# Causal attention with graph layers, then two sliding-window transformer layers

A Trainium2 kernel in Tile, and a series of changes to it. Each change is traced through the code, then its result is given.

The first phase walks 16 head pairs: `project` builds split float32r Q and K and a float32 V, `scores` and `flip_blocks` produce transposed softmax blocks, and `layers` runs two graph layers on them one pair behind. The second phase cuts the work into 8 jobs of 4 tiles; `slot(s)` interleaves the generators `project2`, `turn`, `attend`, `attended2` and `stage_c`, each some slots behind the one before, and the last job's `stage_c` is split into two half-width calls. TensorE writes PSUM banks from the two-bank pools `psT`, `psM`, `pq` and `pl`; VectorE and ScalarE empty them into SBUF tiles, and GpSimd shares the elementwise work on SBUF. Tile supplies every semaphore and gives the slots of each tag in the order of first writes. The pools in `core` and `side` are closed before the second phase's pools take over their bytes.

## The inputs

The reference program's inputs, by name, type and shape:

~~~text
L0_attn_x: float32 [2, 1024, 128]
L0_attn_gamma_in: float32 [128]
L0_attn_Wq: float32 [128, 1024]
L0_attn_Wk: float32 [128, 1024]
L0_attn_Wv: float32 [128, 1024]
L0_attn_gnn_w: float32 [2, 64, 64]
L0_attn_gnn_b: float32 [2, 64]
L0_attn_lin_w: float32 [64, 64]
L0_attn_lin_b: float32 [64]
L0_attn_Wo: float32 [1024, 128]
L0_attn_gamma_out: float32 [128]
L0_ffn_wqkv: float32 [2, 128, 1536]
L0_ffn_q_scale: float32 [2, 64]
L0_ffn_k_scale: float32 [2, 64]
L0_ffn_wo: float32 [2, 512, 128]
L0_ffn_ln_g: float32 [2, 128]
L0_ffn_ln_b: float32 [2, 128]
L0_ffn_w1: float32 [2, 128, 682]
L0_ffn_b1: float32 [2, 682]
L0_ffn_w2: float32 [2, 341, 128]
L0_ffn_b2: float32 [2, 128]
~~~

## The kernel

This version passes the check below.

~~~python
from contextlib import ExitStack
import concourse.bass as bass
import concourse.tile as tile
from concourse import mybir
from concourse.masks import make_identity
from concourse._compat import with_exitstack
F32 = mybir.dt.float32
F32R = mybir.dt.float32r
I32 = mybir.dt.int32
AF = mybir.ActivationFunctionType
ALU = mybir.AluOpType
AX = mybir.AxisListType
PSUM = bass.MemoryType.PSUM
P = 128
B, N, DIM = 2, 1024, 128
NB = N // P
H1, D = 16, 64
NPAIR = H1 // 2
DEPTH, H2 = 2, 8
INNER = H2 * D
HID = 341
WINDOW = 64
CH = 4
NC_ = NB // CH
TC = CH * P
EPS = 1e-5
NEG = -1e30
HCH = [(0, 128), (128, 128), (256, HID - 256)]
@with_exitstack
def sandwich(
    ctx: ExitStack,
    tc: tile.TileContext,
    x,
    gamma_in,
    Wq,
    Wk,
    Wv,
    gnn_w,
    gnn_b,
    lin_w,
    lin_b,
    Wo,
    gamma_out,
    wqkv,
    q_scale,
    k_scale,
    wo,
    ln_g,
    ln_b,
    w1,
    b1,
    w2,
    b2,
    masks,
    rot,
    out,
):
    nc = tc.nc
    T = nc.tensor
    load = {"V": 0.0, "S": 0.0, "G": 0.0}
    class Counted:
        def __init__(self, eng, key, fixed, per):
            self.eng, self.key, self.fixed, self.per = eng, key, fixed, per
        def __getattr__(self, op):
            f = getattr(self.eng, op)
            def issue(*a, **k):
                o = a[1] if op == "tensor_reduce" else k.get("out", a[0] if a else None)
                per = self.per
                if self.key == "G" and op == "tensor_tensor":
                    per = 2.27
                load[self.key] += self.fixed + per * o.free_size()
                m = max(load.values()) - LEASH
                for e in load:
                    load[e] = max(load[e], m)
                return f(*a, **k)
            return issue
    LEASH = 4000.0
    V = Counted(nc.vector, "V", 100.0, 1.04)
    S = Counted(nc.scalar, "S", 160.0, 0.83)
    G = Counted(nc.gpsimd, "G", 65.0, 1.2)
    const = ctx.enter_context(tc.tile_pool(name="const", bufs=1))
    small = ctx.enter_context(tc.tile_pool(name="small", bufs=3))
    def evac(o, i):
        if load["S"] < load["V"]:
            S.copy(o, i)
        else:
            V.tensor_copy(o, i)
    def freer():
        return G if load["G"] < load["V"] else V
    def bank(pool, name, shape):
        return pool.tile(shape, F32, tag="b", name=name)
    def col(ap):
        return ap.rearrange("(p o) -> p o", o=1)
    def f32(ap):
        return ap.bitcast(F32)
    ident = const.tile([P, P], F32, name="ident")
    make_identity(nc, ident)
    mhalf = const.tile([P, NB], F32, name="mhalf")
    G.memset(mhalf, -0.5)
    xh = const.tile([P, N], F32R, name="xh")
    x1 = [
        const.tile([P, NB, DIM], F32, name="x1"),
        f32(xh).rearrange("p (t c) -> p t c", t=NB),
    ]
    X = [const.tile([P, NC_, TC + 2], F32, name=f"X{b}") for b in range(B)]
    lower, upper = slice(0, D), slice(D, P)
    last_table = [None]
    def act(*a, **k):
        i = S.activation(*a, **k).ins
        if last_table[0] is not None:
            tc.add_manual_dep(
                i,
                last_table[0].name,
                mybir.DependencyInfo(
                    mybir.DependencyClass.NoSync, mybir.DependencyReason.DATA
                ),
                reason="table order",
            )
        last_table[0] = i
    def rsqrt(y, x, tmp):
        V.tensor_scalar(tmp.bitcast(I32), x.bitcast(I32), 1, None, ALU.logical_shift_right)
        V.tensor_scalar(
            y.bitcast(I32), tmp.bitcast(I32), -1.0, float(0x5F3759DF), ALU.mult, ALU.add
        )
        for _ in range(3):
            V.tensor_tensor(tmp, y, y, ALU.mult)
            V.scalar_tensor_tensor(tmp, tmp, -0.5, x, ALU.mult, ALU.mult)
            V.scalar_tensor_tensor(y, tmp, 1.5, y, ALU.add, ALU.mult)
    def ln_stats(srcs, twice=False):
        n = len(srcs)
        st = small.tile([P, NB, 6], F32, name="st")
        mv = small.tile([P, NB, 2], F32, name="mv")
        for i, s in enumerate(srcs):
            V.bn_stats(st[:, i, :], s)
            V.bn_aggr(mv[:, i, :], st[:, i, :])
        va = small.tile([P, 3, NB], F32, name="va")
        k, e = (1.0 + EPS, EPS * EPS) if twice else (1.0, EPS)
        V.tensor_scalar(va[:, 0, :n], mv[:, :n, 1], k, e, ALU.mult, ALU.add)
        G.tensor_tensor(va[:, 1, :n], va[:, 0, :n], mhalf[:, :n], ALU.pow)
        return mv, va[:, 1]
    def scaled(dst, src, mv, rs, i):
        V.tensor_scalar(dst, src, mv[:, i, 0:1], rs[:, i : i + 1], ALU.subtract, ALU.mult)
    def ln(dsts, srcs, twice=False):
        mv, rs = ln_stats(srcs, twice)
        for i, (d, s) in enumerate(zip(dsts, srcs)):
            scaled(d, s, mv, rs, i)
    def blocks(t):
        return [t[:, i, :] for i in range(t.shape[1])]
    core, side = ExitStack(), ExitStack()
    def pool(stack, name, bufs, **k):
        return stack.enter_context(tc.tile_pool(name=name, bufs=bufs, reuse_waits="tile", **k))
    psT = pool(ctx, "psT", 2, space=PSUM)
    psM = pool(ctx, "psM", 2, space=PSUM)
    psS = pool(side, "psS", 2, space=PSUM, side="right")
    wp = pool(core, "wp", 1)
    p1 = pool(core, "p1", 1)
    xl = wp.tile([P, N], F32R, name="xl")
    p2 = pool(core, "p2", 2)
    p3 = pool(core, "p3", 3)
    heads = {i: pool(side, f"qk{i}", 1, side="right") for i in (2, 0, 1)}
    wj = pool(side, "wj", 1, side="right")
    px3 = pool(side, "px3", 3, side="right")
    lt = [pool(side, "lt0", 1, side="right"), pool(core, "lt1", 1)]
    vvs = [pool(side, "vv0", 1, side="right"), pool(core, "vv1", 1)]
    def normed(b, g):
        t = x1[0][:, g * 4 : g * 4 + 4, :]
        for h in (0, 2):
            r0 = g * 512 + h * P
            nc.sync.dma_start(
                t[:, h : h + 2, :],
                x[b, r0 : r0 + 2 * P].rearrange("(t p) c -> p t c", p=P),
            )
        yield
        mv, rs = ln_stats(blocks(t), twice=True)
        yield
        for i in range(4):
            scaled(t[:, i, :], t[:, i, :], mv, rs, i)
        yield
    start = [normed(0, g) for g in range(2)]
    next(start[0])
    g_in = wp.tile([P, 1], F32, name="g_in")
    nc.sync.dma_start(g_in, col(gamma_in))
    def weights(name, src, c0, n, k, bufs):
        st = wj.tile([P, n], F32, name=name + "s", bufs=bufs)
        hi = wj.tile([P, n], F32R, name=name + "h", bufs=bufs)
        lo = wj.tile([P, n], F32R, name=name + "l", bufs=bufs)
        nc.sync.dma_start(st, src[:, c0 : c0 + n])
        S.activation(hi, st, AF.Copy, scale=k)
        V.scalar_tensor_tensor(lo, st, k, f32(hi), ALU.mult, ALU.subtract)
        return hi, lo
    masks_sb = const.tile([P, 3, P], F32, name="masks_sb")
    gw = [wp.tile([P, P], F32, name=f"gw{l}") for l in range(2)]
    lw = wp.tile([P, P], F32, name="lw")
    gb = wp.tile([P, 2, D], F32, name="gb")
    lb = wp.tile([P, 1], F32, name="lb")
    wo_sb = wp.tile([P, NPAIR, DIM], F32, name="wo_sb")
    g_out = const.tile([P, DIM], F32, name="g_out")
    def load_rest():
        nc.sync.dma_start(masks_sb, masks)
        for l in range(2):
            nc.sync.dma_start(gb[:, l, :], gnn_b[l].partition_broadcast(P))
            nc.sync.dma_start(lb[l * D : (l + 1) * D, :], col(lin_b))
        for t, src in ((lw, lin_w), (gw[0], gnn_w[0]), (gw[1], gnn_w[1])):
            G.memset(t, 0.0)
            for e in range(2):
                nc.sync.dma_start(t[e * D : (e + 1) * D, e * D : (e + 1) * D], src)
        nc.sync.dma_start(wo_sb, Wo.rearrange("(h p) c -> p h c", p=P))
        nc.sync.dma_start(g_out, gamma_out.partition_broadcast(P))
    wo2 = wp.tile([P, NPAIR, DIM], F32, name="wo2_")
    y0 = wp.tile([P, 1], F32, name="y0")
    def out_weights():
        pt = bank(psT, "pt", [P, 4, P])
        T.transpose(pt[:, 0, :], lw, ident)
        lwT = wp.tile([P, P], F32, name="lwT")
        V.tensor_copy(lwT, pt[:, 0, :])
        for g in range(2):
            pw = bank(psM, "pm", [P, 4, P])
            T.matmul(
                pw.rearrange("p a b -> p (a b)"),
                lwT,
                wo_sb[:, g * 4 : g * 4 + 4, :].rearrange("p a b -> p (a b)"),
                start=True,
                stop=True,
            )
            V.tensor_copy(wo2[:, g * 4 : g * 4 + 4, :], pw)
        pw = bank(psM, "pm", [P, 512])
        for h in range(NPAIR):
            T.matmul(
                pw[:, 0:1], wo_sb[:, h, :], lb, start=h == 0, stop=h == NPAIR - 1
            )
        V.tensor_copy(y0, pw[:, 0:1])
    def turned(g):
        s = slice(g * 512, (g + 1) * 512)
        pt = bank(psT, "pt", [P, 4, P])
        for i in range(4):
            T.transpose(pt[:, i, :], x1[0][:, g * 4 + i, :], ident)
        flat = pt.rearrange("p a b -> p (a b)")
        S.activation(xh[:, s], flat, AF.Copy, scale=g_in)
        V.scalar_tensor_tensor(
            xl[:, s], flat, g_in, f32(xh[:, s]), ALU.mult, ALU.subtract
        )
    def tail(b, tile):
        for g in range(NB // 4):
            y = tile("yb")
            kept = x1[b][:, g * 4 : g * 4 + 4, :]
            t = tile("yx") if b else kept
            rows = slice(g * 512, g * 512 + 512)
            nc.sync.dma_start(t, x[b, rows].rearrange("(t p) c -> p t c", p=P))
            pt = bank(psT, "pt", [P, 4, P])
            for i in range(4):
                T.transpose(pt[:, i, :], X[b][:, g, i * P : (i + 1) * P], ident)
            mv, rs = ln_stats(blocks(pt))
            for i in range(4):
                scaled(y[:, i, :], pt[:, i, :], mv, rs, i)
            yield
            freer().tensor_tensor(
                y, y, g_out.unsqueeze(1).to_broadcast([P, 4, DIM]), ALU.mult
            )
            mv, rs = ln_stats(blocks(y))
            yield
            for i in range(4):
                scaled(y[:, i, :], y[:, i, :], mv, rs, i)
            freer().tensor_tensor(t, t, y, ALU.add)
            if b:
                nc.sync.dma_start(kept, t)
            yield
            mv, rs = ln_stats(blocks(t))
            yield
            for i in range(4):
                scaled(y[:, i, :], t[:, i, :], mv, rs, i)
            yield
            pt = bank(psT, "pt", [P, CH, P])
            for i in range(CH):
                T.transpose(pt[:, i, :], y[:, i, :], ident)
            flat = pt.rearrange("p a b -> p (a b)")
            S.copy(X[b][lower, g, 0:TC], flat[lower, :])
            V.tensor_copy(X[b][upper, g, 1 : TC + 1], flat[upper, :])
            if g == 0:
                G.memset(X[b][upper, 0, 0:1], 0.0)
            else:
                V.tensor_copy(X[b][upper, g, 0:1], X[b][upper, g - 1, TC : TC + 1])
            yield
    class Pair:
        pass
    def pos(jb, ib):
        return 8 * jb + ib if jb < 4 else (7 - jb) * 9 + ib + 1
    count = [0]
    vcur = [None]
    def project(b, hp):
        r = Pair()
        r.b, r.hp = b, hp
        k = b * NPAIR + hp
        r.Q, r.K1, r.K2 = (
            [heads[(2 * k + e) % 3].tile([P, N], F32R, name=nm_) for e in range(2)]
            for nm_ in ("Q", "Kh", "Kl")
        )
        r.LT = [lt[k % 2].tile([P, 36, P], F32, name=f"LT{e}") for e in range(2)]
        r.Z = p2.tile([P, NB, 2], F32, name="Z")
        r.A = p2.tile([P, NB, 2], F32, name="A")
        def qk(wi, c, hi, lo):
            own = [slice(e * D, (e + 1) * D) for e in range(2)]
            s = slice(c * 512, (c + 1) * 512)
            ps = bank(psM, "pm", [P, 512])
            T.matmul(ps, hi, xh[:, s], start=True, stop=False)
            T.matmul(ps, hi, xl[:, s], start=False, stop=False)
            T.matmul(ps, lo, xh[:, s], start=False, stop=True)
            for e in range(2):
                o, t = own[e], own[1 - e]
                if wi == 0:
                    S.copy(r.Q[e][o, s], ps[o, :])
                    V.tensor_tensor(
                        r.Q[e][t, s], ps[o, :], f32(r.Q[e][o, s]), ALU.subtract
                    )
                else:
                    S.copy(r.K1[e][o, s], ps[o, :])
                    V.tensor_tensor(
                        r.K2[e][o, s], ps[o, :], f32(r.K1[e][o, s]), ALU.subtract
                    )
                    nc.sync.dma_start(f32(r.K1[e][t, s]), f32(r.K1[e][o, s]))
                    nc.sync.dma_start(f32(r.K2[e][t, s]), f32(r.K2[e][o, s]))
        def steps():
            wq_ = weights("q", Wq, hp * P, P, D**-0.5, 1)
            wk_ = weights("k", Wk, hp * P, P, 1.0, 1)
            if hp % 2 == 0:
                hi, lo = weights("v", Wv, hp * P, 2 * P, 1.0, 1)
                vv = vcur[0] = vvs[k // 2 % 2].tile([P, NB, 2 * P], F32, name="vv")
            r.V = vcur[0][:, :, (hp % 2) * P : (hp % 2 + 1) * P]
            def values():
                for g in range(NB // 2):
                    if hp % 2 == 0:
                        pv = bank(psM, "pm", [P, 2, 2 * P])
                        for i in range(2):
                            rows = slice((g * 2 + i) * P, (g * 2 + i + 1) * P)
                            o = pv[:, i, :]
                            T.matmul(o, xh[:, rows], hi, start=True, stop=False)
                            T.matmul(o, xh[:, rows], lo, start=False, stop=False)
                            T.matmul(o, xl[:, rows], hi, start=False, stop=True)
                        evac(vv[:, g * 2 : g * 2 + 2, :], pv)
                    yield
            if k:
                yield from values()
            for c in range(2):
                qk(1, c, *wk_)
                yield
                qk(0, c, *wq_)
                yield
            if not k:
                yield from values()
        return r, steps()
    def scores(r, e, ib):
        w = (ib + 1) * P
        ps = bank(psS, "ps_s", [P, 2, 512])
        for c in range((w + 511) // 512):
            n = min(512, w - c * 512)
            s = slice(c * 512, c * 512 + n)
            lhs = r.Q[e][:, ib * P : w]
            T.matmul(ps[:, c, :n], lhs, r.K2[e][:, s], start=True, stop=False)
            T.matmul(ps[:, c, :n], lhs, r.K1[e][:, s], start=False, stop=True)
        flat = ps.rearrange("p a b -> p (a b)")
        dg = flat[:, ib * P : w]
        V.tensor_tensor(dg, dg, masks_sb[:, 2, :], ALU.add)
        nm = small.tile([P, 1], F32, name="nm")
        V.tensor_reduce(nm, flat[:, :w], AX.X, ALU.max, negate=True)
        ex = px3.tile([P, N], F32, name="ex", tag="ex")
        z = r.Z[:, ib, e : e + 1]
        act(ex[:, :w], flat[:, :w], AF.Exp, bias=nm, accum_out=z)
        V.reciprocal(z, z)
        freer().tensor_scalar(ex[:, :w], ex[:, :w], z, 1.0, ALU.mult, ALU.mult)
        return ex
    def flip_blocks(r, e, ib, ex):
        w = (ib + 1) * P
        junk = p1.tile([P, P], F32, name="junk")
        V.scalar_tensor_tensor(
            junk,
            ex[:, ib * P : w],
            1.0,
            ident,
            ALU.mult,
            ALU.mult,
            accum_out=r.A[:, ib, e : e + 1],
        )
        for j0 in range(0, ib + 1, 4):
            js = list(range(j0, min(j0 + 4, ib + 1)))
            if j0:
                js = js[::-1]
            n = len(js)
            pt = bank(psT, "pt", [P, 4, P])
            for i, j in enumerate(js):
                T.transpose(pt[:, i, :], ex[:, j * P : (j + 1) * P], ident)
            p0 = pos(js[0], ib)
            st = 8 if j0 == 0 else 9
            evac(r.LT[e][:, p0 : p0 + st * (n - 1) + 1 : st, :], pt[:, :n, :])
    def spread(r, c, F, pv, j0, j1):
        for jb in range(j0, j1):
            i0 = max(jb, 4 * c)
            o = (i0 - 4 * c) * P
            nb = 4 * c + 4 - i0
            for e in range(2):
                hd = slice(e * D, (e + 1) * D)
                q0 = pos(jb, i0)
                T.matmul(
                    pv[hd, o:],
                    F[:, jb, hd],
                    r.LT[e][:, q0 : q0 + nb, :],
                    start=jb == 0,
                    stop=jb == 4 * c + 3,
                )
            yield nb * 0.23
    def eh(t):
        return t.rearrange("p t (e d) -> p t e d", e=2)
    def graph(r, l, aggT, F, dst, c):
        s = slice(4 * c, 4 * c + 4)
        freer().tensor_tensor(
            eh(dst[:, s]),
            eh(F[:, s]),
            gb[:, l : l + 1, :].unsqueeze(1).to_broadcast([P, 4, 2, D]),
            ALU.add,
        )
        pg = bank(psM, "pm", [P, 4, P])
        for i in range(4):
            T.matmul(
                pg[:, i, :], aggT[:, i * P : (i + 1) * P], gw[l], start=True, stop=True
            )
        t = p2.tile([P, 4, P], F32, name="gt", bufs=1)
        V.tensor_tensor(
            eh(t), eh(pg), r.rdeg[:, s, :].unsqueeze(3).to_broadcast([P, 4, 2, D]), ALU.mult
        )
        freer().tensor_tensor(dst[:, s, :], dst[:, s, :], t, ALU.add)
    def self_loops(r, c):
        for e in range(2):
            p0, st = (0, 9) if c == 0 else (8, 8)
            d = r.LT[e][:, p0 : p0 + 3 * st + 1 : st, :]
            G.affine_select(
                out=d,
                in_=d,
                compare_op=ALU.not_equal,
                fill=1.0,
                base=0,
                pattern=[[0, 4], [-1, P]],
                channel_multiplier=1,
            )
    def layers(r, before):
        oma = p2.tile([P, NB, 2], F32, name="oma")
        r.rdeg = p2.tile([P, NB, 2], F32, name="rdeg")
        V.tensor_scalar(oma, r.A, -1.0, 1.0, ALU.mult, ALU.add)
        V.tensor_scalar(r.rdeg, oma, 1.0, None, ALU.add)
        V.reciprocal(r.rdeg, r.rdeg)
        r.oT = []
        r.f1 = p1.tile([P, NB, P], F32, name="f1")
        f0 = p1.tile([P, NB, P], F32, name="f0")
        def attended(c, pv):
            b4 = slice(4 * c, 4 * c + 4)
            oT = p3.tile([P, 512], F32, name="oT")
            r.oT.append(oT)
            evac(oT, pv)
            cv = p2.tile([P, 4, P], F32, name="cv", bufs=1)
            freer().tensor_tensor(
                eh(cv),
                eh(r.V[:, b4]),
                oma[:, b4].unsqueeze(3).to_broadcast([P, 4, 2, D]),
                ALU.mult,
            )
            self_loops(r, c)
            pt = bank(psT, "pt", [P, 4, P])
            for i in range(4):
                T.transpose(pt[:, i, :], cv[:, i, :], ident)
            aggT = p2.tile([P, 512], F32, name="aggT")
            V.tensor_tensor(aggT, pt.rearrange("p a b -> p (a b)"), oT, ALU.add)
            return aggT
        def gelu(t, c):
            act(t[:, 4 * c : 4 * c + 4], t[:, 4 * c : 4 * c + 4], AF.Gelu)
        pv = bank(psM, "pm", [P, 512])
        yield from spread(r, 0, r.V, pv, 0, 4)
        aggT = attended(0, pv)
        yield 0.45
        if before:
            b_graph, b_rest = before
            yield from b_graph()
        graph(r, 0, aggT, r.V, f0, 0)
        gelu(f0, 0)
        yield 0.48
        pv = bank(psM, "pm", [P, 512])
        yield from spread(r, 1, r.V, pv, 0, 3)
        if before:
            yield from b_rest()
        yield from spread(r, 1, r.V, pv, 3, 8)
        aggT = attended(1, pv)
        yield 0.45
        pv = bank(psM, "pm", [P, 512])
        yield from spread(r, 0, f0, pv, 0, 2)
        graph(r, 0, aggT, r.V, f0, 1)
        gelu(f0, 1)
        yield 0.48
        yield from spread(r, 0, f0, pv, 2, 4)
        aggT = p2.tile([P, 512], F32, name="aggT")
        evac(aggT, pv)
        pv = bank(psM, "pm", [P, 512])
        yield from spread(r, 1, f0, pv, 0, 2)
        graph(r, 1, aggT, f0, r.f1, 0)
        yield 0.48
        yield from spread(r, 1, f0, pv, 2, 8)
        aggT = p2.tile([P, 512], F32, name="aggT")
        evac(aggT, pv)
        def last_graph():
            graph(r, 1, aggT, f0, r.f1, 1)
            for c in range(2):
                gelu(r.f1, c)
            yield 0.48
        def rest():
            for c in range(2):
                s = slice(c * 512, (c + 1) * 512)
                pt = bank(psT, "pt", [P, 4, P])
                for i in range(4):
                    T.transpose(pt[:, i, :], r.f1[:, 4 * c + i, :], ident)
                fT = p2.tile([P, 512], F32, name="fT")
                evac(fT, pt.rearrange("p a b -> p (a b)"))
                yield 0.45
                py = bank(psM, "pm", [P, 512])
                T.matmul(py, wo_sb[:, r.hp, :], r.oT[c], start=True, stop=False)
                T.matmul(py, wo2[:, r.hp, :], fT, start=False, stop=True)
                y = X[r.b][:, c, 0:TC]
                if r.hp == 0:
                    S.activation(y, py, AF.Identity, bias=y0)
                else:
                    V.tensor_tensor(y, py, y, ALU.add)
                yield 1.7
        r.left = (last_graph, rest)
    class Layer:
        pass
    def load_layer(l, wp):
        w = Layer()
        w.tab = wp.tile([P, NB, 2, 2, D], F32, name="tab")
        nc.sync.dma_start(w.tab.rearrange("p t a w d -> p t (a w) d"), rot)
        w.qkv = [wp.tile([P, 3 * INNER], F32R, name=f"wqkv{i}{l}") for i in range(2)]
        for c in range(3):
            s = slice(c * INNER, (c + 1) * INNER)
            st = qfive.tile([P, INNER], F32, name="wst", tag="v")
            nc.sync.dma_start(st, wqkv[l, :, s])
            S.copy(w.qkv[0][:, s], st)
            V.tensor_tensor(w.qkv[1][:, s], st, f32(w.qkv[0][:, s]), ALU.subtract)
        qs = wp.tile([P, 2, D], F32, name="qs")
        nc.sync.dma_start(qs[:, 0, :], q_scale[l].partition_broadcast(P))
        nc.sync.dma_start(qs[:, 1, :], k_scale[l].partition_broadcast(P))
        h = D // 2
        for a, o, n in ((0, 0, D), (1, h, h)):
            for p in range(0, D, n):
                t = w.tab[:, :, a, :, p : p + n]
                sc = qs[:, :, (p + o) % D : (p + o) % D + n]
                freer().tensor_tensor(t, t, sc.unsqueeze(1).to_broadcast([P, NB, 2, n]), ALU.mult)
        w.wo = wp.tile([P, INNER // P, DIM], F32, name=f"wo{l}")
        nc.sync.dma_start(w.wo, wo[l].rearrange("(h p) c -> p h c", p=P))
        st1 = qfive.tile([P, 2, H2, D], F32, name="w1st", tag="raw", bufs=4)
        st1 = st1.rearrange("p w h d -> p (w h d)")[:, : 6 * P].rearrange(
            "p (a b c) -> p a b c", a=2, b=3
        )
        G.memset(st1[:, :, 2, HID - 2 * P :], 0.0)
        nc.sync.dma_start(
            st1.rearrange("p a b c -> p a (b c)")[:, :, 0:HID],
            w1[l].rearrange("p (a c) -> p a c", a=2),
        )
        lg = wp.tile([P, 1], F32, name="lg")
        lb = wp.tile([P, 1], F32, name="lb")
        nc.sync.dma_start(lg, col(ln_g[l]))
        nc.sync.dma_start(lb, col(ln_b[l]))
        w.w1 = [wp.tile([P, 2, 3, P], F32R, name=f"w1{i}{l}") for i in range(2)]
        S.activation(w.w1[0], st1, AF.Copy, scale=lg)
        V.scalar_tensor_tensor(w.w1[1], st1, lg, f32(w.w1[0]), ALU.mult, ALU.subtract)
        w.b1 = wp.tile([P, 2, 3], F32, name=f"b1{l}")
        G.memset(w.b1, 0.0)
        for g in range(2):
            for c, (o, m) in enumerate(HCH):
                nc.sync.dma_start(
                    w.b1[:m, g, c : c + 1], col(b1[l, g * HID + o : g * HID + o + m])
                )
        def bias():
            pb = bank(psM, "pm", [P, 512])
            for g in range(2):
                for c in range(3):
                    i = g * 3 + c
                    T.matmul(pb[:, i : i + 1], st1[:, g, c, :], lb, start=True, stop=True)
            bf = w.b1.rearrange("p a b -> p (a b)")
            V.tensor_tensor(bf, pb[:, 0:6], bf, ALU.add)
        w.bias = bias
        w.w2 = wp.tile([P, 3, DIM], F32, name=f"w2{l}")
        G.memset(w.w2[:, 2, :], 0.0)
        for c, (o, m) in enumerate(HCH):
            nc.sync.dma_start(w.w2[:m, c, :], w2[l, o : o + m, :])
        w.b2 = wp.tile([P, 1], F32, name=f"b2{l}")
        nc.sync.dma_start(w.b2, col(b2[l]))
        return w
    class Job:
        pass
    hd2 = D // 2
    def begin_a(j):
        j.hh = qrot.tile([P, TC], F32R, name="hh")
        j.hl = qrot.tile([P, TC], F32R, name="hl")
        S.copy(j.hh, j.X[:, 0:TC])
        V.tensor_tensor(j.hl, j.X[:, 0:TC], f32(j.hh), ALU.subtract)
        j.KT = kts[jobs.index(j) % 2].tile([P, 4, WINDOW + TC], F32, name="KT")
        j.v, j.vo, j.QT, j.raw, j.ss = [], [], [], [], []
    def project2(j, t):
        w, c = j.w, j.c
        cols = slice(t * P, (t + 1) * P)
        tb = c * CH + t
        def part(i):
            o = bank(pq, "ps_qkv", [P, INNER])
            s = slice(i * INNER, (i + 1) * INNER)
            T.matmul(o, j.hh[:, cols], w.qkv[0][:, s], start=True, stop=False)
            T.matmul(o, j.hh[:, cols], w.qkv[1][:, s], start=False, stop=False)
            T.matmul(o, j.hl[:, cols], w.qkv[0][:, s], start=False, stop=True)
            return o
        raw = qfive.tile([P, 2, H2, D], F32, name="raw", tag="raw", bufs=4)
        j.raw.append(raw)
        if t % 2 == 0:
            j.ss.append(small.tile([P, 3, 2, 2 * H2], F32, name="ss", bufs=4))
        ss = j.ss[t // 2]
        for i in range(2):
            ps = part(i)
            r = raw[:, i]
            S.copy(r.rearrange("p h d -> p (h d)"), ps)
            sq = qrot.tile([P, H2, D], F32, name="sq")
            S.activation(sq.rearrange("p h d -> p (h d)"), ps, AF.Square)
            V.tensor_reduce(ss[:, 0, t % 2, i * H2 : (i + 1) * H2], sq, AX.X, ALU.add)
            qb = qrot.tile([P, H2, D], F32, name="qb")
            for a, o in ((0, hd2), (hd2, 0)):
                V.tensor_tensor(
                    qb[:, :, a : a + hd2],
                    r[:, :, o : o + hd2],
                    w.tab[:, tb, 1, i, a : a + hd2].unsqueeze(1).to_broadcast([P, H2, hd2]),
                    ALU.mult,
                )
            freer().tensor_tensor(
                r, r, w.tab[:, tb, 0, i].unsqueeze(1).to_broadcast([P, H2, D]), ALU.mult
            )
            freer().tensor_tensor(r, r, qb, ALU.add)
            yield
        if t % 2:
            x, y, tmp = (ss[:, i].rearrange("p t h -> p (t h)") for i in range(3))
            V.tensor_scalar_max(x, x, 1e-24)
            rsqrt(y, x, tmp)
        ps = part(2)
        v = qfive.tile([P, INNER], F32, name="v", tag="v")
        vo = qfive.tile([P, INNER], F32, name="vo")
        evac(v, ps)
        if t == 0 and c == 0:
            G.memset(vo[:D, :], 0.0)
        else:
            before = j.v[-1] if t else j.prev.v[-1]
            nc.sync.dma_start(vo[:D, :], before[D:P, :])
        nc.sync.dma_start(vo[D:P, :], v[:D, :])
        j.v.append(v)
        j.vo.append(vo)
        yield
    def rn(j, t, i):
        return j.ss[t // 2][:, 1, t % 2, i * H2 : (i + 1) * H2]
    def turn(j, t):
        raw = j.raw[t]
        freer().tensor_tensor(
            raw[:, 1], raw[:, 1], rn(j, t, 1).unsqueeze(2).to_broadcast([P, H2, D]), ALU.mult
        )
        QT = qfive.tile([P, 4, P], F32, name="QT", bufs=3)
        j.QT.append(QT)
        if t == 0 and j.c == 0:
            G.memset(j.KT[:, :, 0:WINDOW], 0.0)
        elif t == 0:
            G.tensor_copy(j.KT[:, :, 0:WINDOW], j.prev.KT[:, :, TC : TC + WINDOW])
        k0 = WINDOW + t * P
        for i, dst in ((0, QT), (1, j.KT[:, :, k0 : k0 + P])):
            pt = bank(psT, "pt", [P, 4, P])
            for hp in range(4):
                T.transpose(
                    pt[:, hp, :],
                    raw[:, i, 2 * hp : 2 * hp + 2, :].rearrange("p h d -> p (h d)"),
                    ident,
                )
            evac(dst, pt)
            yield
    def attend(j, t):
        mask = masks_sb[:, 1 if j.c == 0 and t == 0 else 0, :]
        rq = small.tile([P, 2, 4], F32, name="rq8")
        V.tensor_scalar(
            rq, rn(j, t, 0).rearrange("p (h e) -> p e h", e=2), -1.0, None, ALU.mult
        )
        nm = small.tile([P, 8], F32, name="nm8")
        z = small.tile([P, 8], F32, name="z8")
        sm = j.sm = qtwo.tile([P, 8, P], F32, name="sm")
        for e in range(2):
            ps = bank(pl, "ps_l", [P, 4, P])
            rows = slice(e * D, (e + 1) * D)
            for hp in range(4):
                for wn in range(2):
                    q0 = wn * WINDOW
                    k0 = t * P + q0
                    T.matmul(
                        ps[wn * D : (wn + 1) * D, hp, :],
                        j.QT[t][rows, hp, q0 : q0 + WINDOW],
                        j.KT[rows, hp, k0 : k0 + 2 * WINDOW],
                        start=True,
                        stop=True,
                    )
            for hp in range(4):
                i = e * 4 + hp
                V.tensor_tensor_reduce(
                    out=sm[:, i, :],
                    in0=ps[:, hp, :],
                    in1=mask,
                    scale=rq[:, e, hp : hp + 1],
                    scalar=3e38,
                    op0=ALU.add,
                    op1=ALU.min,
                    accum_out=nm[:, i : i + 1],
                )
            for hp in range(4):
                i = e * 4 + hp
                act(
                    sm[:, i, :],
                    sm[:, i, :],
                    AF.Exp,
                    bias=nm[:, i : i + 1],
                    scale=-1.0,
                    accum_out=z[:, i : i + 1],
                )
            h4 = slice(e * 4, e * 4 + 4)
            V.reciprocal(z[:, h4], z[:, h4])
            freer().tensor_tensor(
                sm[:, h4], sm[:, h4], z[:, h4].unsqueeze(2).to_broadcast([P, 4, P]), ALU.mult
            )
            yield
    def attended2(j, t, sm):
        if t == 0:
            j.OT = qone.tile([P, 4, TC], F32, name="OT")
        pT = []
        for g in range(2):
            pt = bank(psT, "pt", [P, 4, P])
            for i in range(4):
                T.transpose(pt[:, i, :], sm[:, g * 4 + i, :], ident)
            pT.append(qtwo.tile([P, 4, P], F32, name="pT", bufs=3))
            evac(pT[g], pt)
            yield
        po = bank(psM, "pm", [P, 4, P])
        for hp in range(4):
            for wn in range(2):
                q = slice(wn * WINDOW, (wn + 1) * WINDOW)
                for e in range(2):
                    hd = slice((2 * hp + e) * D, (2 * hp + e + 1) * D)
                    T.matmul(
                        po[e * D : (e + 1) * D, hp, q],
                        (j.v if wn else j.vo)[t][:, hd],
                        pT[e][:, hp, q],
                        start=True,
                        stop=True,
                    )
        evac(j.OT[:, :, t * P : (t + 1) * P], po)
        yield
    def stage_c(j, t0=0, nt=CH):
        w, W = j.w, nt * P
        c0 = t0 * P
        cols = slice(c0, c0 + W)
        halves = ((lower, cols), (upper, slice(c0 + 1, c0 + W + 1)))
        last = j.l == DEPTH - 1
        def first(t, prev):
            if t0:
                return
            if prev is None:
                G.memset(t[upper, 0:1], 0.0)
            else:
                V.tensor_copy(t[upper, 0:1], prev[upper, TC : TC + 1])
        px = bank(psM, "pm", [P, TC])[:, :W]
        for hp in range(4):
            T.matmul(px, w.wo[:, hp, :], j.OT[:, hp, cols], start=hp == 0, stop=hp == 3)
            if hp < 3 and nt == CH:
                yield
        if t0 == 0:
            j.xa = qtwo.tile([P, TC + 2], F32, name="xa")
        xa = j.xa
        for rows, s in halves:
            V.tensor_tensor(xa[rows, s], px[rows, :], j.X[rows, s], ALU.add)
        first(xa, j.prev.xa if j.c else None)
        yield
        pt = bank(psT, "pt", [P, CH, P])
        for i in range(nt):
            T.transpose(pt[:, i, :], xa[:, c0 + i * P : c0 + (i + 1) * P], ident)
        hn = qone.tile([P, CH, P], F32, name="hn", bufs=2)[:, :nt]
        ln(blocks(hn), [pt[:, i, :] for i in range(nt)])
        yield
        yield
        yield
        pt = bank(psT, "pt", [P, CH, P])
        for i in range(nt):
            T.transpose(pt[:, i, :], hn[:, i, :], ident)
        hT = [qone.tile([P, TC], F32R, name=f"hT{i}", bufs=2)[:, :W] for i in range(2)]
        flat = pt.rearrange("p a b -> p (a b)")[:, :W]
        S.copy(hT[0], flat)
        V.tensor_tensor(hT[1], flat, f32(hT[0]), ALU.subtract)
        yield
        yield
        m = qone.tile([P, 3, TC], F32, name="m")
        for i in range(3):
            pa = bank(psM, "pm", [P, TC])[:, :W]
            pg = bank(psM, "pm", [P, TC])[:, :W]
            for g, o in ((1, pg), (0, pa)):
                T.matmul(o, w.w1[0][:, g, i, :], hT[0], start=True, stop=False)
                T.matmul(o, w.w1[0][:, g, i, :], hT[1], start=False, stop=False)
                T.matmul(o, w.w1[1][:, g, i, :], hT[0], start=False, stop=True)
            ge = qtwo.tile([P, TC], F32, name="ge", bufs=2)[:, :W]
            act(ge, pg, AF.Gelu, bias=w.b1[:, 1, i : i + 1])
            V.scalar_tensor_tensor(
                m[:, i, cols], pa, w.b1[:, 0, i : i + 1], ge, ALU.add, ALU.mult
            )
            yield
        px = bank(psM, "pm", [P, TC])[:, :W]
        for i in range(3):
            T.matmul(px, w.w2[:, i, :], m[:, i, cols], start=i == 0, stop=i == 2)
            if i < 2 and nt == CH:
                yield
        for rows, s in halves:
            V.scalar_tensor_tensor(
                j.X[rows, cols if last else s],
                px[rows, :],
                w.b2[rows, :],
                xa[rows, s],
                ALU.add,
                ALU.add,
            )
        if not last:
            first(j.X, j.prev.X if j.c else None)
        yield
        if last:
            pt = bank(psT, "pt", [P, CH, P])
            for i in range(nt):
                T.transpose(pt[:, i, :], j.X[:, c0 + i * P : c0 + (i + 1) * P], ident)
            o = qone.tile([P, CH, P], F32, name="o", tag="hn", bufs=2)[:, :nt]
            ln(blocks(o), [pt[:, i, :] for i in range(nt)])
            b0 = j.c * CH + t0
            freer().tensor_tensor(o, o, x1[j.b][:, b0 : b0 + nt, :], ALU.add)
            nc.sync.dma_start(
                out[j.b, b0 * P : (b0 + nt) * P, :].rearrange("(t p) d -> p t d", p=P), o
            )
            yield
    jobs = []
    for l in range(DEPTH):
        for b in range(B):
            for c in range(NC_):
                j = Job()
                j.l, j.b, j.c = l, b, c
                j.prev = jobs[-1] if c else None
                jobs.append(j)
    tiles = [(j, t) for j in jobs for t in range(CH)]
    n = len(tiles)
    soft = {}
    ends = {}
    lay = {}
    def at(s):
        return tiles[s] if 0 <= s < n else None
    LAG_C = 8
    SPLIT = 2
    def slot(s):
        ga1 = ga2 = gb1 = gb2 = gc = gd = None
        i = (s - LAG_C) // CH
        if 0 <= i < len(jobs):
            if s % CH == 0:
                whole = i < len(jobs) - 1
                ends[i] = stage_c(jobs[i]) if whole else stage_c(jobs[i], 2, 2)
            gc = ends[i]
        if s >= n + SPLIT:
            if s == n + SPLIT:
                ends["half"] = stage_c(jobs[-1], 0, 2)
            gd = ends["half"]
        if at(s - 4):
            gb2 = attended2(*at(s - 4), soft.pop(s - 4))
        if at(s - 3):
            gb1 = attend(*at(s - 3))
        if at(s - 2):
            ga2 = turn(*at(s - 2))
        if at(s):
            j, t = at(s)
            if t == 0:
                j.w = lay[j.l]
                j.X = X[j.b][:, j.c, :]
                begin_a(j)
            ga1 = project2(j, t)
        if s < n:
            parts = gb1, ga1, gb2, gc, gb1, ga1, gb2, gc, ga1, ga2, gc, gb2, ga2, gc
        else:
            parts = gb1, gb1, ga2, ga2, gc, gd, gb2, gb2, gb2, gc, gd, gc, gd, gc, gd
        for g in parts:
            if g is not None:
                next(g, None)
                yield
        if gb1 is not None:
            soft[s - 3] = at(s - 3)[0].sm
    WORK = 15.4 + 0.9 + 2 + 4.3
    nxt, first = project(0, 0)
    def opening():
        yield from start[1]
        turned(1)
        for _ in first:
            yield
        out_weights()
    for _ in start[0]:
        pass
    turned(0)
    next(first)
    next(start[1])
    load_rest()
    next(first)
    order = [(b, hp) for b in range(B) for hp in range(NPAIR)]
    blk_order = [(e, ib) for e in range(2) for ib in (0, 7, 1, 6, 2, 5, 3, 4)]
    first_order = [
        (e, ib) for ibs in ((0, 1, 2, 3), (7, 4, 6, 5)) for e in range(2) for ib in ibs
    ]
    pend, last, extra = None, None, opening()
    DELAY = 1
    for k, (b, hp) in enumerate(order):
        r = nxt
        done = spent = 0.0
        waiting = []
        todo = None
        if k + 1 < len(order):
            nxt, todo = project(*order[k + 1])
            if hp == NPAIR - 1:
                for g in range(2):
                    turned(g)
        if b == 0 and hp in (3, 4):
            extra = normed(1, hp - 3)
        if b == 1 and hp == 2:
            extra = tail(0, lambda n_: p1.tile([P, 4, DIM], F32, name=n_))
        for i, (e, ib) in enumerate(blk_order if k else first_order):
            waiting.append((r, e, ib, scores(r, e, ib)))
            if len(waiting) > DELAY:
                flip_blocks(*waiting.pop(0))
            if extra and (not k or i % 4 == 0):
                next(extra, None)
            if todo and i % 2:
                next(todo, None)
            spent += 0.3 + 0.22 * (ib + 1)
            if pend:
                while done < WORK * spent / 24:
                    w = next(pend, None)
                    if w is None:
                        break
                    done += w
        while waiting:
            flip_blocks(*waiting.pop(0))
        if todo:
            for _ in todo:
                pass
        if pend:
            for _ in pend:
                pass
        pend = layers(r, last.left if last else None)
        last = r
    side.close()
    right, left = ExitStack(), ExitStack()
    ctx.enter_context(right)
    ctx.enter_context(left)
    pq = pool(right, "pq", 2, space=PSUM, side="right")
    pl = pool(right, "pl", 2, space=PSUM, side="right")
    w0 = pool(right, "w0", 1, side="right")
    qrot = pool(right, "qrot", 2, side="right")
    qfive = pool(right, "qfive", 5, side="right")
    kts = [pool(right, "kt0", 1, side="right"), None]
    lay[0] = load_layer(0, w0)
    def both():
        yield from pend
        for g in last.left:
            yield from g()
    def first_slots(k):
        for s in range(k):
            yield from slot(s)
    EARLY = 3
    fill = first_slots(EARLY)
    done, steps = 0.0, 0
    for w in both():
        done += w
        while steps < 20 * done / (WORK + 5.0):
            next(fill, None)
            steps += 1
    for _ in fill:
        pass
    lay[0].bias()
    core.close()
    kts[1] = pool(left, "kt1", 1)
    qone = pool(left, "qone", 1)
    qtwo = pool(left, "qtwo", 2)
    w1p = pool(left, "w1p", 1)
    extra = tail(1, lambda n_: qone.tile([P, CH, P], F32, name=n_, tag="hn", bufs=2))
    for s in range(EARLY, n + LAG_C + CH):
        if s == 12:
            lay[1] = load_layer(1, w1p)
        if s == 14:
            lay[1].bias()
        for i, _ in enumerate(slot(s)):
            if i % 5 == 0:
                next(extra, None)
_INS = [
    "L0_attn_x", "L0_attn_gamma_in", "L0_attn_Wq", "L0_attn_Wk", "L0_attn_Wv",
    "L0_attn_gnn_w", "L0_attn_gnn_b", "L0_attn_lin_w", "L0_attn_lin_b", "L0_attn_Wo",
    "L0_attn_gamma_out", "L0_ffn_wqkv", "L0_ffn_q_scale", "L0_ffn_k_scale", "L0_ffn_wo",
    "L0_ffn_ln_g", "L0_ffn_ln_b", "L0_ffn_w1", "L0_ffn_b1", "L0_ffn_w2", "L0_ffn_b2",
]
_OUTS = [((B, N, DIM), "float32")]
def _constants():
    import numpy as np
    f = np.float32
    i = np.arange(P)[:, None]
    j = np.arange(P)[None, :]
    q = i % WINDOW
    band = (j >= q) & (j <= q + WINDOW)
    first = band & ((i >= WINDOW) | (j >= WINDOW))
    masks = np.stack([np.where(ok, 0.0, NEG) for ok in (band, first, j <= i)], axis=1)
    half = np.arange(0, D, 2, dtype=f)
    inv = f(1.0) / f(10000.0) ** (half / f(D))
    t = np.arange(N, dtype=f)
    fr = (t[:, None] * inv[None, :]).astype(f).astype(np.float64)
    base = (half + f(0.4 * D)) / f(1.4 * D)
    power = (t - N // 2) / f(WINDOW // 2)
    scale = base[None, :].astype(np.float64) ** power[:, None].astype(np.float64)
    cos, sin = np.cos(fr), np.sin(fr)
    both = lambda a, b: np.concatenate([a, b], axis=1)
    qk = 8.0
    rot = np.stack(
        [
            both(cos * scale, cos * scale) * qk,
            both(cos / scale, cos / scale),
            both(-sin * scale, sin * scale) * qk,
            both(-sin / scale, sin / scale),
        ],
        axis=1,
    )
    rot = rot.reshape(NB, P, 4, D).transpose(1, 0, 2, 3)
    return np.ascontiguousarray(masks, dtype=f), np.ascontiguousarray(rot, dtype=f)
def kernel(**inputs):
    import numpy as _np
    import concourse.bacc as _bacc
    import concourse.tile as _tile
    from concourse import mybir as _mybir
    from concourse.bass_utils import run_bass_kernel_spmd as _run
    nc = _bacc.Bacc("TRN2", target_bir_lowering=False, num_devices=1)
    masks, rot = _constants()
    arrays, args = {}, []
    for name, a in [(n, inputs[n]) for n in _INS] + [("masks", masks), ("rot", rot)]:
        a = _np.ascontiguousarray(a)
        arrays[f"in_{name}_dram"] = a
        args.append(nc.dram_tensor(f"in_{name}_dram", a.shape, _mybir.dt.from_np(a.dtype), kind="ExternalInput").ap())
    for i, (shape, dtype) in enumerate(_OUTS):
        dt = _mybir.dt.from_np(_np.dtype(dtype))
        args.append(nc.dram_tensor(f"out_{i}_dram", shape, dt, kind="ExternalOutput").ap())
    with _tile.TileContext(nc, schedule_with_timeline_sim=True) as tc:
        sandwich(tc, *args)
    r = _run(nc, [arrays], core_ids=[0])
    got = tuple(r.results[0][f"out_{i}_dram"] for i in range(len(_OUTS)))
    return got[0]
~~~

## The check

Each version is built for the chip and then run in the instruction-level simulator with its race detector on. The run must end, and the outputs must be finite and agree with the reference within bounds. A version can fail by a data race (a PSUM bank conflict among them), a semaphore race, a deadlock, NaN or inf, wrong values, a read of memory that it has not written, or a refusal by the build. The simulator fills memory that was never written with NaN and refuses most reads of bytes that still belong to an earlier tile. Tile gives a tile its slot at its first write; tiles of one tag take their slots in the order in which the code first writes them, while other ready work may be reordered; a deadlock over slots is found when the kernel is built.

## Change 1, to the kernel above

~~~diff
--- before.py
+++ after.py
@@ -879,11 +879,7 @@
                 j.X = X[j.b][:, j.c, :]
                 begin_a(j)
             ga1 = project2(j, t)
-        if s < n:
-            parts = gb1, ga1, gb2, gc, gb1, ga1, gb2, gc, ga1, ga2, gc, gb2, ga2, gc
-        else:
-            parts = gb1, gb1, ga2, ga2, gc, gd, gb2, gb2, gb2, gc, gd, gc, gd, gc, gd
-        for g in parts:
+        for g in (gb1, ga1, gb2, gc, gb1, ga1, gb2, gc, ga1, ga2, gc, gb2, ga2, gc, gd, gd, gd, gd):
             if g is not None:
                 next(g, None)
                 yield
~~~

The change replaces the two orderings of `parts` in `slot` with one list for every slot, in which four pulls of `gd` follow all the others. Two things are to be checked: whether in the drain slots every generator still gets enough `next` calls to finish, and whether the two final `stage_c` generators hand over the single-buffered `m` and the `psM` banks without a circular wait.

From slot 32 on `at(s)` gives `None`, so the list holds per slot two pulls of `gb1`, two of `ga2`, three of `gb2`, four of `gc` and four of `gd`. `attend` and `turn` yield twice, `attended2` three times. `stage_c(jobs[6])` yields 16 times and gets 16 pulls in slots 32 to 35. Each half yields 11 times; `gc` gives 16 pulls in slots 36 to 39, `gd` 40 in slots 34 to 43. All finish.

Job 6 reads `m` last at its pull 15 in slot 35, and the first half first writes its `m` at pull 7, among the `gd` pulls that close that slot. The first half reads `m` last at pull 10 in slot 36; the second half writes its own at pull 7 in slot 37. Each last read is emitted before the next first write.

In `psM`, `px` of slot 35 is complete before the first half's `pg` and `pa`, and `px` of slot 36 drains into `xa` without needing any later bank. No holder waits for a tile behind it.

Verdict: it passes the check.

Result: the version passed the check.

## Change 2, to the kernel above

~~~diff
--- before.py
+++ after.py
@@ -882,7 +882,7 @@
         if s < n:
             parts = gb1, ga1, gb2, gc, gb1, ga1, gb2, gc, ga1, ga2, gc, gb2, ga2, gc
         else:
-            parts = gb1, gb1, ga2, ga2, gc, gd, gb2, gb2, gb2, gc, gd, gc, gd, gc, gd
+            parts = gb1, gb1, ga2, ga2, gb2, gb2, gb2, gc, gd, gc, gd, gc, gd, gc, gd
         for g in parts:
             if g is not None:
                 next(g, None)
~~~

In the drain slots the change moves the first pulls of `gc` and `gd` behind the three pulls of `gb2`. Two things are to be checked: whether `attended2` and `stage_c` still take and release the two `psM` banks in an order that can be scheduled, and whether the previous job's last read of `m` is still emitted before the half-width `stage_c` first writes its own `m`.

In slot 32 the third `gb2` pull fills `po` for tile 28, and its `evac` is the first write of job 7's `OT`. `OT` has one slot, held by job 6 until the four `px` matmuls of `gc` pulls 1 to 4, of which the first is now emitted later. `po` holds one `psM` bank and `px` takes the other. Those matmuls read only `w.wo` and job 6's `OT`, nothing from `po`, so they run, `OT` is freed and `po` is emptied. In slots 33 to 35 `po` goes into an `OT` that job 7 already owns, and the `px`, `pg` and `pa` behind it find banks.

In slot 35 job 6 makes pulls 13 to 16 and the first half pulls 5 to 8, alternating with `gc` in front. Job 6's last `w.w2` matmul on `m` is pull 15, the third `gc`; the first half's first write of `m` is pull 7, the third `gd`, directly behind it. The first half reads `m` last at pull 10 in slot 36, before the second half writes at pull 7 in slot 37.

Verdict: it passes the check.

Result: the version passed the check.

## Change 3, on top of change 1

~~~diff
--- before.py
+++ after.py
@@ -194,7 +194,7 @@
     gb = wp.tile([P, 2, D], F32, name="gb")
     lb = wp.tile([P, 1], F32, name="lb")
     wo_sb = wp.tile([P, NPAIR, DIM], F32, name="wo_sb")
-    g_out = const.tile([P, DIM], F32, name="g_out")
+    g_out = wp.tile([P, DIM], F32, name="g_out")
     def load_rest():
         nc.sync.dma_start(masks_sb, masks)
         for l in range(2):
@@ -754,6 +754,7 @@
         yield
     def stage_c(j, t0=0, nt=CH):
         w, W = j.w, nt * P
+        px = bank(psM, "pm", [P, TC])[:, :W]
         c0 = t0 * P
         cols = slice(c0, c0 + W)
         halves = ((lower, cols), (upper, slice(c0 + 1, c0 + W + 1)))
@@ -765,10 +766,9 @@
                 G.memset(t[upper, 0:1], 0.0)
             else:
                 V.tensor_copy(t[upper, 0:1], prev[upper, TC : TC + 1])
-        px = bank(psM, "pm", [P, TC])[:, :W]
         for hp in range(4):
             T.matmul(px, w.wo[:, hp, :], j.OT[:, hp, cols], start=hp == 0, stop=hp == 3)
-            if hp < 3 and nt == CH:
+            if hp < 3:
                 yield
         if t0 == 0:
             j.xa = qtwo.tile([P, TC + 2], F32, name="xa")
@@ -811,7 +811,7 @@
         px = bank(psM, "pm", [P, TC])[:, :W]
         for i in range(3):
             T.matmul(px, w.w2[:, i, :], m[:, i, cols], start=i == 0, stop=i == 2)
-            if i < 2 and nt == CH:
+            if i < 2:
                 yield
         for rows, s in halves:
             V.scalar_tensor_tensor(
@@ -853,7 +853,7 @@
     def at(s):
         return tiles[s] if 0 <= s < n else None
     LAG_C = 8
-    SPLIT = 2
+    SPLIT = 3
     def slot(s):
         ga1 = ga2 = gb1 = gb2 = gc = gd = None
         i = (s - LAG_C) // CH
~~~

The change moves `g_out` into `wp`, requests the first `px` earlier in `stage_c`, makes its matmul loops yield at every width, and sets `SPLIT` to 3. Two things are to be checked: whether every read of `g_out` by `tail` comes before `core.close()` releases `wp`, and whether the first half's reads of `m` are emitted before the second half writes its `m`.

`core.close()` precedes `extra = tail(1, ...)`, and `tail(1)` multiplies `y` by `g_out` at pulls 2 and 8, in slots 3 and 6. In code order, padded to 32 bytes, `g_out` occupies bytes 10304 to 10816 of `wp`. On the freed space `kt1` takes 9216 bytes, so the first `hn` slot of `qone`, 9216 to 11264, covers `g_out`. The first tile written in that tag is `yx`, and it is still live when `yb` is written, so both slots are needed: `yb` waits for the release of `g_out`, which waits for the multiply that reads `yb`.

Pull 6 of `tail`, in slot 5, transposes `y` into a `psT` bank, and the `pt` tiles of `turn` for tile 3 stand behind it. So `raw` keeps tiles 3 to 6 in its 4 slots, `vo` tiles 2 to 6 in its 5, tile 7 fills both `pq` banks, and job 0 keeps the one `KT` of `kt0` that job 2 needs.

`m` is a second fault: in slot 38 the first half's reads, pulls 13 to 15, follow the second half's pulls 10 to 12, whose `pa` tiles block `psM`. Slot 5 stops scheduling first.

Verdict: it deadlocks.

Result: the version deadlocked.

~~~text
DeadlockException: Deadlock detected!
Tile KT_10519 (needed by I-10945, InstMemset from kernel.py::75) is waiting for a slot of tag 'KT' (without tag= or offset=, a tile's tag is its name) of pool 'kt0' (bufs=1); all of that tag's slots are held by KT_9403.
Tile raw_10389 (needed by I-10394, InstTensorCopy from kernel.py::75) is waiting for a slot of tag 'raw' (without tag= or offset=, a tile's tag is its name) of pool 'qfive' (bufs=4); all of that tag's slots are held by raw_10072, raw_10242, raw_9798, raw_9928.
Tile vo_10479 (needed by I-10481, InstDMACopy from kernel.py::649) is waiting for a slot of tag 'vo' (without tag= or offset=, a tile's tag is its name) of pool 'qfive' (bufs=5); all of that tag's slots are held by vo_10008, vo_10157, vo_10322, vo_9597, vo_9861.
[cut]
~~~

## Change 4, on top of change 1

This one passes the check and is taken as given; a later change starts from it.

~~~diff
--- before.py
+++ after.py
@@ -754,6 +754,7 @@
         yield
     def stage_c(j, t0=0, nt=CH):
         w, W = j.w, nt * P
+        px = bank(psM, "pm", [P, TC])[:, :W]
         c0 = t0 * P
         cols = slice(c0, c0 + W)
         halves = ((lower, cols), (upper, slice(c0 + 1, c0 + W + 1)))
@@ -765,10 +766,9 @@
                 G.memset(t[upper, 0:1], 0.0)
             else:
                 V.tensor_copy(t[upper, 0:1], prev[upper, TC : TC + 1])
-        px = bank(psM, "pm", [P, TC])[:, :W]
         for hp in range(4):
             T.matmul(px, w.wo[:, hp, :], j.OT[:, hp, cols], start=hp == 0, stop=hp == 3)
-            if hp < 3 and nt == CH:
+            if hp < 3:
                 yield
         if t0 == 0:
             j.xa = qtwo.tile([P, TC + 2], F32, name="xa")
@@ -811,7 +811,7 @@
         px = bank(psM, "pm", [P, TC])[:, :W]
         for i in range(3):
             T.matmul(px, w.w2[:, i, :], m[:, i, cols], start=i == 0, stop=i == 2)
-            if i < 2 and nt == CH:
+            if i < 2:
                 yield
         for rows, s in halves:
             V.scalar_tensor_tensor(
@@ -853,16 +853,16 @@
     def at(s):
         return tiles[s] if 0 <= s < n else None
     LAG_C = 8
-    SPLIT = 2
+    SPLIT = 3
     def slot(s):
         ga1 = ga2 = gb1 = gb2 = gc = gd = None
         i = (s - LAG_C) // CH
         if 0 <= i < len(jobs):
             if s % CH == 0:
-                whole = i < len(jobs) - 1
+                whole = True
                 ends[i] = stage_c(jobs[i]) if whole else stage_c(jobs[i], 2, 2)
             gc = ends[i]
-        if s >= n + SPLIT:
+        if s >= n + 100:
             if s == n + SPLIT:
                 ends["half"] = stage_c(jobs[-1], 0, 2)
             gd = ends["half"]
~~~

## Change 5, on top of change 1

~~~diff
--- before.py
+++ after.py
@@ -853,7 +853,7 @@
     def at(s):
         return tiles[s] if 0 <= s < n else None
     LAG_C = 8
-    SPLIT = 2
+    SPLIT = 3
     def slot(s):
         ga1 = ga2 = gb1 = gb2 = gc = gd = None
         i = (s - LAG_C) // CH
~~~

The change raises `SPLIT` from 2 to 3, so the first-half `stage_c` of the last job starts one slot later. Two things are to be checked: whether the first half has written and read its single-buffered `m` before the second half first writes its own, and whether `j.xa` is allocated and its columns filled before the second half uses it.

The first half now starts in slot 35, the second in slot 36, each with four pulls a slot, and the list puts every `gc` before the `gd` pulls. A half writes `m` at pulls 7, 8 and 9 and reads it in the `w.w2` matmuls of pull 10. Slot 36 ends with the first half's pulls 7 and 8. Slot 37 begins with the second half's pulls 5 to 8, which write its own `m`, and only then come the first half's pulls 9 and 10.

`m` has one slot, held by the first half until pull 10. At the second half's pull 7 the Gelu frees `pg`, but `pa` stays until the blocked write of `m`. Pull 8 leaves a second `pa`, so both `psM` banks are held. The first half's pull 9 needs a bank for its `pg` and gets none; pull 10 cannot follow, `m` is not released, and neither `pa` is. The circle is closed.

`j.xa` is allocated and filled at the first half's pull 1 in slot 35, before the second half's pull 1 in slot 36, so that place holds.

Verdict: it deadlocks.

Result: the version deadlocked.

~~~text
DeadlockException: Deadlock detected!
Tile m_14798 (needed by I-14809, InstTensorScalarPtr from kernel.py::75) is waiting for a slot of tag 'm' (without tag= or offset=, a tile's tag is its name) of pool 'qone' (bufs=1); all of that tag's slots are held by m_14768.
Tile pm_14822 (needed by I-14823, InstMatmult from kernel.py::802) is waiting for a slot of tag 'b' of pool 'psM' (bufs=2); all of that tag's slots are held by pm_14799, pm_14810.
If the tiles on a line above must be live at the same time, raise bufs= for their tag or give some of them another tag.
  line 1045, in kernel: with _tile.TileContext(nc, schedule_with_timeline_sim=True) as tc:
~~~

## Change 6, on top of change 4

~~~diff
--- before.py
+++ after.py
@@ -859,10 +859,10 @@
         i = (s - LAG_C) // CH
         if 0 <= i < len(jobs):
             if s % CH == 0:
-                whole = True
+                whole = i < len(jobs) - 1
                 ends[i] = stage_c(jobs[i]) if whole else stage_c(jobs[i], 2, 2)
             gc = ends[i]
-        if s >= n + 100:
+        if s >= n + SPLIT:
             if s == n + SPLIT:
                 ends["half"] = stage_c(jobs[-1], 0, 2)
             gd = ends["half"]
~~~

The change restores the split of the last job into two half-width `stage_c` generators, with `SPLIT` at 3 and yields in every matmul loop. Two things are to be checked: whether `j.xa` is created and filled by the first half before the second half writes its columns, and whether the first half's last reads of `m` are emitted before the second half's first write of `m`.

In the version it starts from the matmul loops yield at every width, so a half takes 16 pulls. The first half's pulls 1 to 4 in slot 35 end with `j.xa = qtwo.tile(...)` and its adds, which fill columns 0 to 255 in `lower` and 1 to 256 in `upper`. The second half's adds come at its pull 4 in slot 36. That place holds.

Both halves write `m` at pulls 10, 11 and 12 and read it at 13 to 15. The first half writes in slot 37 and reads in slot 38. The second half makes pulls 9 to 12 in slot 38, and the list puts `gc` before `gd`, so its three `pg`/`pa` pairs and its `m` precede the first half's `px`.

`m` has one slot, held until the matmuls into that `px`. At pulls 10 and 11 the Gelu frees `pg`, but each `pa` stays for a write of `m` that cannot start: both `psM` banks are held. Pull 12's `pg` waits for a bank, and `px` stands behind it in the same tag. `px` is never written, `m` never released, no `pa` freed.

Verdict: it deadlocks.

Result: the version deadlocked.

~~~text
DeadlockException: Deadlock detected!
Tile m_14809 (needed by I-14820, InstTensorScalarPtr from kernel.py::75) is waiting for a slot of tag 'm' (without tag= or offset=, a tile's tag is its name) of pool 'qone' (bufs=1); all of that tag's slots are held by m_14775.
Tile pm_14833 (needed by I-14834, InstMatmult from kernel.py::802) is waiting for a slot of tag 'b' of pool 'psM' (bufs=2); all of that tag's slots are held by pm_14810, pm_14821.
If the tiles on a line above must be live at the same time, raise bufs= for their tag or give some of them another tag.
  line 1045, in kernel: with _tile.TileContext(nc, schedule_with_timeline_sim=True) as tc:
~~~

## Change 7, to the kernel above

~~~diff
--- before.py
+++ after.py
@@ -902,7 +902,8 @@
     turned(0)
     next(first)
     next(start[1])
-    load_rest()
+    nc.sync.dma_start(masks_sb, masks)
+    nc.sync.dma_start(wo_sb, Wo.rearrange("(h p) c -> p h c", p=P))
     next(first)
     order = [(b, hp) for b in range(B) for hp in range(NPAIR)]
     blk_order = [(e, ib) for e in range(2) for ib in (0, 7, 1, 6, 2, 5, 3, 4)]
@@ -983,8 +984,14 @@
     kts[1] = pool(left, "kt1", 1)
     qone = pool(left, "qone", 1)
     qtwo = pool(left, "qtwo", 2)
+    qnx = pool(left, "qnx", 5)
     w1p = pool(left, "w1p", 1)
-    extra = tail(1, lambda n_: qone.tile([P, CH, P], F32, name=n_, tag="hn", bufs=2))
+    extra = tail(
+        1,
+        lambda n_: qnx.tile([P, TC + 2], F32, name=n_, tag="nx")[:, :TC].rearrange(
+            "p (t c) -> p t c", t=4
+        ),
+    )
     for s in range(EARLY, n + LAG_C + CH):
         if s == 12:
             lay[1] = load_layer(1, w1p)
~~~

The change replaces the call of `load_rest` with the loads of `masks_sb` and `wo_sb` alone, and gives the second `tail` its tiles from a new five-buffer pool `qnx`. Two things are to be checked: whether `qnx` fits in SBUF beside the other open pools, and whether `lw`, `lb`, `gw`, `gb` and `g_out` are written before `out_weights`, `graph` and `tail` read them.

Per partition the right side holds `w0` 30.125, `qrot` 16, `qfive` 42 and `kt0` 9 KiB: 97.125. The left holds `const` and `small`, 21.5 together, `kt1` 9, `qone` 26 and `qtwo` 22.06: 78.56. A `qnx` tile of 514 float32 is 2056 bytes, padded to 2080, and five of them take 10.16 KiB. That is 185.8 KiB. The Trainium skill's page "SBUF — State Buffer" gives 208 KiB usable, so no more than 22.2 KiB remain for `w1p`.

`w1p` needs `tab` 8, two `wqkv` 12, two `w1` 6, `wo` 2, `w2` 1.5, `qs` 0.5 and `lg`, `lb`, `b1` and `b2`, padded to 32 bytes each, 0.125: 30.125 KiB. It does not fit, and the pool cannot be placed.

At the second place only `masks_sb` and `wo_sb` are loaded. The memsets and loads of `lw` and `gw` and the loads of `lb`, `gb` and `g_out` stood in `load_rest`, so `T.transpose(pt[:, 0, :], lw, ident)` reads memory nobody wrote. That is a second fault, but the build already stops at the space for `w1p`, before any run.

Verdict: the build refuses it.

Result: the version was refused by the build.

~~~text
ValueError: Not enough space for pool "w1p" with 30.125 kb per partition, max_allocated=0 in MemoryType.SB. There was 22 kb per partition left
  Pool allocated at kernel.py:151
  line 1057, in kernel: sandwich(tc, *args)
~~~

## Change 8, to the kernel above

~~~diff
--- before.py
+++ after.py
@@ -778,10 +778,10 @@
         first(xa, j.prev.xa if j.c else None)
         yield
         pt = bank(psT, "pt", [P, CH, P])
-        for i in range(nt):
-            T.transpose(pt[:, i, :], xa[:, c0 + i * P : c0 + (i + 1) * P], ident)
-        hn = qone.tile([P, CH, P], F32, name="hn", bufs=2)[:, :nt]
-        ln(blocks(hn), [pt[:, i, :] for i in range(nt)])
+        for i in range(CH):
+            T.transpose(pt[:, i, :], xa[:, i * P : (i + 1) * P], ident)
+        hn = qone.tile([P, CH, P], F32, name="hn")
+        ln(blocks(hn), [pt[:, i, :] for i in range(CH)])
         yield
         yield
         yield
~~~

The change makes `stage_c` transpose and normalise all `CH` blocks of `xa` from column 0 whatever `t0` and `nt` are, and drops `bufs=2` from `hn`. Two things are to be checked: whether both half-width calls read only written columns of `xa` and pass on the blocks of `hn` that belong to `c0`, and whether tag `hn` has enough slots for all its users.

In the first half of job 7 the adds fill `xa` up to column 255 in `lower` and 256 in `upper`, while `for i in range(CH)` transposes columns 0 to 511 at pull 2 in slot 34. The columns beyond are not yet written. In the second half the blocks for `c0` are 2 and 3, but `T.transpose(pt[:, i, :], hn[:, i, :], ident)` runs over `range(nt)` and passes on blocks 0 and 1. That place is faulty in the second half.

`qone` is opened with one buffer, and the new `hn` names no count, so it asks for 1. Its tag is its name. The tiles of `tail(1)` and the tile `o` ask for `tag="hn", bufs=2`. All tiles of a tag share one set of `bufs` slots in a pool, so the tag cannot have 1 and 2 together.

`tail(1)` requests its first `hn` tiles in slot 3. `stage_c` for job 0 begins in slot 8 and reaches its `hn` at pull 5, in slot 9, where the build refuses the request. The second half's fault lies in slot 37, so the tag is met first.

Verdict: the build refuses it.

Result: the version was refused by the build.

~~~text
AssertionError: In a pool, same tags must have the same bufs, align_bytes and offset, but bufs 1 != 2 or align_bytes 32 != 32 or offset None != None for hn
  line 1050, in kernel: sandwich(tc, *args)
  line 993, in sandwich: for i, _ in enumerate(slot(s)):
  line 888, in slot: next(g, None)
  line 783, in stage_c: hn = qone.tile([P, CH, P], F32, name="hn")
~~~

## Change 9, on top of change 1

~~~diff
--- before.py
+++ after.py
@@ -194,7 +194,7 @@
     gb = wp.tile([P, 2, D], F32, name="gb")
     lb = wp.tile([P, 1], F32, name="lb")
     wo_sb = wp.tile([P, NPAIR, DIM], F32, name="wo_sb")
-    g_out = const.tile([P, DIM], F32, name="g_out")
+    g_out = wp.tile([P, DIM], F32, name="g_out")
     def load_rest():
         nc.sync.dma_start(masks_sb, masks)
         for l in range(2):
@@ -754,6 +754,7 @@
         yield
     def stage_c(j, t0=0, nt=CH):
         w, W = j.w, nt * P
+        px = bank(psM, "pm", [P, TC])[:, :W]
         c0 = t0 * P
         cols = slice(c0, c0 + W)
         halves = ((lower, cols), (upper, slice(c0 + 1, c0 + W + 1)))
@@ -811,7 +812,7 @@
         px = bank(psM, "pm", [P, TC])[:, :W]
         for i in range(3):
             T.matmul(px, w.w2[:, i, :], m[:, i, cols], start=i == 0, stop=i == 2)
-            if i < 2 and nt == CH:
+            if i < 2:
                 yield
         for rows, s in halves:
             V.scalar_tensor_tensor(
@@ -853,7 +854,7 @@
     def at(s):
         return tiles[s] if 0 <= s < n else None
     LAG_C = 8
-    SPLIT = 2
+    SPLIT = 3
     def slot(s):
         ga1 = ga2 = gb1 = gb2 = gc = gd = None
         i = (s - LAG_C) // CH
~~~

The change moves `g_out` into `wp`, requests one more `px`, never written and so without a bank, at the top of `stage_c`, makes the `w.w2` loop yield at every width, and sets `SPLIT` to 3. Two things are to be checked: whether the first half finishes with `m` before the second half first writes its own `m`, and whether `g_out` still holds its bytes whenever `tail` reads it, given `core.close()`.

The `w.wo` loop of a half still does not yield, so the first half, started in slot 35, writes `m` at pulls 7, 8 and 9 and reads it at 10 to 12. Pulls 9 to 12 close slot 37, behind the second half's pulls 7 and 8. Those leave two `pa` in both `psM` banks, waiting for the one `m` slot, while pull 9 needs a bank. That is a fault, but it lies in slot 37.

`g_out` now lies in `wp`, which `core.close()` gives up before `tail(1)` exists, and `tail(1)` reads it in slots 3 and 6. In code order `g_out` takes bytes 10304 to 10816 of `wp`; with `kt1` on the first 9216, the first `hn` slot of `qone` covers them. `yx`, the first tile written in that tag, is still live when `yb` is written, so both slots are needed: `yb` waits for `g_out`, and `g_out` for the multiply that reads `yb`.

`tail`'s transposes of `y`, pull 6 in slot 5, are due in `psT` before the `pt` of `turn` for tile 3. `KT` of job 0, 4 `raw` and 5 `vo` stay held, tile 7 fills both `pq` banks, and scheduling stops there first.

Verdict: it deadlocks.

Result: the version deadlocked.

~~~text
DeadlockException: Deadlock detected!
Tile KT_10519 (needed by I-10946, InstMemset from kernel.py::75) is waiting for a slot of tag 'KT' (without tag= or offset=, a tile's tag is its name) of pool 'kt0' (bufs=1); all of that tag's slots are held by KT_9403.
Tile raw_10389 (needed by I-10394, InstTensorCopy from kernel.py::75) is waiting for a slot of tag 'raw' (without tag= or offset=, a tile's tag is its name) of pool 'qfive' (bufs=4); all of that tag's slots are held by raw_10072, raw_10242, raw_9798, raw_9928.
Tile vo_10479 (needed by I-10481, InstDMACopy from kernel.py::649) is waiting for a slot of tag 'vo' (without tag= or offset=, a tile's tag is its name) of pool 'qfive' (bufs=5); all of that tag's slots are held by vo_10008, vo_10157, vo_10322, vo_9597, vo_9861.
[cut]
~~~
